# A change to a kernel

A Trainium2 kernel in raw Bass. Each change is traced through the code before it is run; then its result is given, and at the end why.

## The inputs

From the reference program:

~~~python
kernel_name = 'mk_xattn_ffn_d2_seqx_r8_7acc7f'
~~~

The reference program's inputs, by name, type and shape:

~~~text
x: float32 [8, 256, 128]
ctx_1024: float32 [8, 256, 128]
mask_Bx16xS2_ik1: int32 [8, 16, 256]
L0_xattn_Wq: float32 [128, 128]
L0_xattn_bq: float32 [128]
L0_xattn_Wk: float32 [128, 128]
L0_xattn_bk: float32 [128]
L0_xattn_Wv: float32 [128, 128]
L0_xattn_bv: float32 [128]
L0_ffn_W_router: float32 [128, 8]
L0_ffn_b_router: float32 [8]
L0_ffn_W1: float32 [8, 128, 512]
L0_ffn_b1: float32 [8, 512]
L0_ffn_W2: float32 [8, 512, 128]
L0_ffn_b2: float32 [8, 128]
L1_xattn_w_q: float32 [1024, 128]
L1_xattn_w_k: float32 [1024, 128]
L1_xattn_w_v: float32 [1024, 128]
L1_xattn_w_o: float32 [128, 1024]
L1_ffn_W_gate: float32 [128, 8]
L1_ffn_Wg: float32 [8, 128, 352]
L1_ffn_Wu: float32 [8, 128, 352]
L1_ffn_Wd: float32 [8, 352, 128]
~~~

## The kernel

This version passes the check below. Parts that the changes do not touch are left out, as marked.

~~~python
from contextlib import ExitStack
import numpy as np
import concourse.bass as bass
import concourse.mybir as mybir
from concourse.alu_op_type import AluOpType as ALU
F32, F32R, BF16 = mybir.dt.float32, mybir.dt.float32r, mybir.dt.bfloat16
I32, U32 = mybir.dt.int32, mybir.dt.uint32
ACT = mybir.ActivationFunctionType
AX = mybir.AxisListType.X
P = 128
B, S, D, H = 8, 256, 128, 16
QT = S // P
T = B * S
TT = T // P
DK0 = D // H
DK1 = 64
HB = 4
G = H // HB
M1 = H // 2
E, TOPK = 8, 2
F0, F1 = 512, 352
C0 = F0 // P
C1 = -(-F1 // P)
FP1 = C1 * P
NTILE = 40
REGION = T + P
ROWS = E * REGION + P
PAY = D + 1
NOWHERE = 5000
EPS = 1e-5
# ... lines 31 to 36 left out
_n = 0
for _name, _w in (("ident", P), ("cq", 1), ("ck", 1), ("one8", E), ("choice", TOPK * E), ("region", E),
                  ("lots", T // P), ("tile", NTILE), ("dest", TT * TOPK)):
    _c[_name] = (_n, _n + _w)
    _n += _w
CF = _n
_b = {}
_n = 0
for _name, _w in (("tri", P), ("ones", P), ("ident", P), ("causal", 2 * P), ("selq", G * P), ("selk", G * P)):
    _b[_name] = (_n, _n + _w)
    _n += _w
CB = _n
def constants():
    f = np.zeros((P, CF), np.float32)
    p = np.arange(P)
    f[:, slice(*_c["ident"])] = np.eye(P)
    f[:, _c["cq"][0]] = (p % 32 >= 16) & (p % 32 < 24)
    f[:, _c["ck"][0]] = (p % 32 >= 8) & (p % 32 < 16)
    f[:, slice(*_c["one8"])] = 1
    f[:, slice(*_c["choice"])] = np.tile(np.arange(E), TOPK)
    f[:, slice(*_c["region"])] = np.arange(E) * REGION
    f[:, slice(*_c["lots"])] = np.arange(T // P) * P
    f[:, slice(*_c["tile"])] = np.arange(NTILE)
    dest = p[:, None, None] + P * np.arange(TT)[None, :, None] + T * np.arange(TOPK)[None, None, :]
    f[:, slice(*_c["dest"])] = dest.reshape(P, -1)
    b = np.zeros((P, CB), np.float32)
    b[:, slice(*_b["tri"])] = p[:, None] < p[None, :]
    b[:, slice(*_b["ones"])] = 1
    b[:, slice(*_b["ident"])] = np.eye(P)
    b[:, slice(*_b["causal"])] = np.tile(np.where(p[None, :] > p[:, None], -MASKED1, 0), (1, 2))
    for h in range(H):
# ... lines 68 to 73 left out
def program(nc, a, out):
    xs = [nc.dram_tensor(f"dispatch{n}", (ROWS, PAY), F32, kind="Internal").ap() for n in range(2)]
    yc = [nc.dram_tensor(f"results{n}", (TOPK * T, D), F32, kind="Internal").ap() for n in range(2)]
    with ExitStack() as ctx:
        def sb(name, shape, dt=F32):
            return ctx.enter_context(nc.sbuf_tensor(name, shape, dt))
        ps = ctx.enter_context(nc.psum_tensor("ps", [P, 8, 512], F32))
# ... lines 81 to 131 left out
        before = sb("before", [1, NTILE])
# ... lines 133 to 144 left out
        def cst(name):
            return cf[:, slice(*_c[name])]
        def cstb(name):
            return cb[:, slice(*_b[name])]
        ident = cst("ident")
        maskraw = work[0:H, 8192:8192 + T].bitcast(I32).rearrange("h (b s) -> h b s", b=B)
        dest = cst("dest").rearrange("p (t c) -> p t c", c=TOPK)
# ... lines 152 to 165 left out
        w1p = ra[:, :].rearrange("p (w l n) -> p w l n", w=3, l=2)
        qt1 = work[:, 0:4096].rearrange("p (r m n) -> p r m n", r=2, m=M1)
        kt1 = work[:, 4096:8192].rearrange("p (r m n) -> p r m n", r=2, m=M1)
        v1 = work[:, 8192:12288].rearrange("p (r t n) -> p r t n", r=2, t=QT)
        p1 = work[:, 12288:13824].rearrange("p (r h n) -> p r h n", r=2, h=2)
# ... lines 171 to 179 left out
        once = """consts_in bias_in xa_in xb_in wv_in wr_in wo_in b1_in b2_in mask_in
            st_in0 st_in1 wqk_in wqk_hi he_pad wqk_split wup_split st_split w2_in wd_in
            cb_ready mask_ready v0_clear v0_ready bias_ready blank_set blank_ready slots_blank0 slots_blank1
            qk_chi v_evac a_psum a_max mt_psum qm_ready b_psum b_exp ot_psum o_rec o_mul base_set mx_clear
            s_psum s_max s_nb s_exp s_rec s_norm pt_psum pt_evac v1_evac op_psum wl_hi wl_split up_in0 up_in1 up_hi up_lo km_clear km_in0 km_in1 fin_in0 fin_in1 fin_in2 fin_in3 fin_one fin_sum out_done
            passed_sp passed_ve passed_po""".split()
        twice = dict(ctx_in0=64, ctx_in1=64, ctx_hi=B, ctx_split=B, ln_stats0=4 * B, ln_stats1=4 * B, rs_chain0=14 * B, rs_chain1=14 * B, rs_ready0=B, rs_ready1=B, xn_ready=B, xt_psum=B, x_hi=B, x_split=B,
# ... lines 187 to 194 left out
        s = {n: ctx.enter_context(nc.semaphore(n)) for n in [*once, *twice]}
        def after(l, name, count):
            return s[name], count + l * twice[name]
        block = ctx.enter_context(nc.Block())
        def settle(eng):
            eng.sem_inc(s[{nc.sync: "passed_sp", nc.vector: "passed_ve"}.get(eng, "passed_po")], 1)
        def no(b):
            return 2 * b[0] + b[1]
        def par(b):
            return b[1] % 2
        def half(b):
            return b[0] + b[1] // 2
        def off(b, d):
            return (b[0], b[1] + d)
        def tno(t):
            return 4 * t[0] + t[1]
        def tq(t):
            return t[0] + t[1] // 4
        def pipeline(eng, prologue, body, epilogue):
            prologue()
            body((0, 0), True, False)
            with eng.Fori(0, 2) as i:
                body((i, 1), True, True)
                body((i, 2), True, True)
            for k in (5, 6, 7):
                body((0, k), k < 7, True)
            epilogue((0, 7))
        def pieces(b):
            q0 = {0: 0, 5: 4, 6: 8, 7: 12}.get(no(b)) if isinstance(b[0], int) else None
            return [] if q0 is None else list(range(q0, q0 + 4))
        def piece_parts(q):
            return stage[:, q % 2, 0:F1], w_up[:, 2 * q * F1:(2 * q + 1) * F1], w_up[:, (2 * q + 1) * F1:(2 * q + 2) * F1]
        def ahead(b, d):
            return not isinstance(b[0], int) or 0 <= no(b) + d < B
        def need(eng, sem, count):
            if not (isinstance(count, int) and count <= 0):
                eng.wait_ge(sem, count)
        def batches(eng, body):
            body((0, -1))
            body((0, 0))
            with eng.Fori(0, 2) as i:
                body((i, 1))
                body((i, 2))
            for k in (5, 6, 7, 8):
                body((0, k))
# ... lines 240 to 250 left out
        def experts_of(eng, l, i):
            return eng.value_load(tile_e[0:1, l, bass.ds(i, 1)], min_val=0, max_val=8 ** 6 - 1)
        def expert(table, t, d):
            return (table >> (3 * (t[1] % 4 - d + 3))) & 7
        def live(known, d):
            return known - d >= 0 and (known < NTILE or known - d < NTILE)
        @block.sync
        def _(sp):
# ... lines 259 to 276 left out
            def context(l, c):
                sp.wait_ge(*after(l, "v_psum", (no(c) - 1) * (4 if l else 1)))
                settle(sp)
                sp.wait_ge(*after(l, "ctx_split", no(c) - 1))
                settle(sp)
                sp.dma_start(ct[:, par(c), :], a["ctxT"][:, bass.ds(no(c) * S, S)]).then_inc(s[f"ctx_in{par(c)}"], 16)
            def alone(c, hf):
                sp.wait_ge(*after(0, "qk_ready", 4 * no(c) + 1 + 2 * hf))
                settle(sp)
                need(sp, s["a_psum"], H * (no(c) - 1) + 8 * (hf + 1))
                settle(sp)
                for j in range(HB):
                    rows = slice(32 * j, 32 * j + 32)
                    dst = km[rows, 8 * hf:8 * hf + 8, :].rearrange("p (g j) n -> p g j n", g=2)[:, :, j, :]
                    sp.dma_start(dst.bitcast(F32), kb[rows, par(c), 2 * hf:2 * hf + 2, :].bitcast(F32)).then_inc(s[f"km_in{hf}"], 16)
            def body0(b):
                if ahead(b, 1):
                    alone(off(b, 1), 1)
                if ahead(b, 3):
                    context(0, off(b, 3))
                if ahead(b, 2):
                    alone(off(b, 2), 0)
# ... lines 299 to 320 left out
            def results(l, c):
                for ch in range(TOPK):
                    src = yc[l][bass.ds(ch * T + no(c) * S, S), :].rearrange("(t p) d -> p t d", p=P)
                    sp.dma_start(ybuf[:, par(c), ch, :, :], src).then_inc(s[f"y_in{par(c)}"], 16)
            def all_out(l):
                for k in range(4):
                    sp.wait_ge(*after(l, f"es_out{k}", 16 * (NTILE // 4)))
# ... lines 328 to 346 left out
        def _(pe):
            m = ps[:, 7, :]
            def transpose_x(l, c, free):
                if free:
                    pe.wait_ge(*free)
                pe.wait_ge(*after(l, "xn_ready", no(c) + 1))
                for t in range(QT):
                    tr = pe.transpose(m[:, t * P:(t + 1) * P], xn[:, par(c), t, :], ident)
                tr.then_inc(s["xt_psum"], 1)
            def project0(c, u):
# ... lines 357 to 363 left out
                else:
                    pe.wait_ge(*after(0, "qk_ready", 4 * no(c) + 4 - u))
                sel = cstb("selk" if w else "selq")[0:H, :]
                for gi in range(2):
                    g = 2 * gp + gi
                    o = ps[:, BANK0[u], gi * S:(gi + 1) * S]
                    for n, (i, j) in enumerate(((0, 0), (1, 0), (0, 1))):
                        pe.matmul(o, wqk[:, w, i, g * P:(g + 1) * P], hl[:, par(c), w, j, :], start=(n == 0), stop=False)
                    mm = pe.matmul(o, sel[:, g * P:(g + 1) * P], maskb[:, bass.ds(no(c), 1), :], start=False, stop=True)
                mm.then_inc(s["qk_psum"], 1)
            def values0(c):
                pe.wait_ge(*after(0, "qk_ready", 4 * no(c) + 3))
                for t in range(QT):
                    mm = pe.matmul(ps[:, 4, t * P:(t + 1) * P], ct[:, par(c), t * P:(t + 1) * P], wv0[:, :],
                                   start=True, stop=True)
                mm.then_inc(s["v_psum"], 1)
            def scores_q(c, h):
                g, j = divmod(h, HB)
                if h % 8 == 0:
                    pe.wait_ge(*after(0, "qk_ready", 4 * no(c) + 2 + h // 4))
                    pe.wait_ge(s[f"km_in{h // 8}"], 16 * HB * (no(c) + 1))
                need(pe, s["a_max"], H * no(c) + h - 1)
                for t in range(QT):
                    mm = pe.matmul(ps[:, h % 2, t * S:(t + 1) * S], qb[:, par(c), g, t * P:(t + 1) * P], km[:, h, :],
                                   start=True, stop=True)
                mm.then_inc(s["a_psum"], 1)
            def transpose_max(c, gp):
                pe.wait_ge(s["a_max"], H * no(c) + 8 * gp + 8)
                for t in range(QT):
                    tr = pe.transpose(m[:, t * P:(t + 1) * P], mx0[:, gp, t, :], ident)
                tr.then_inc(s["mt_psum"], 1)
            def scores_k(b, h):
                g, j = divmod(h, HB)
                if h % 8 == 0:
                    pe.wait_ge(s["qm_ready"], 2 * no(b) + h // 8 + 1)
                need(pe, s["b_exp"], H * no(b) + h - 1)
                for t in range(QT):
                    mm = pe.matmul(ps[:, 2 + h % 2, t * S:(t + 1) * S], kb[32 * j:32 * j + 32, par(b), g, t * P:(t + 1) * P],
                                   qb[32 * j:32 * j + 32, par(b), g, :], start=True, stop=True)
                mm.then_inc(s["b_psum"], 1)
            def mix0(b, g):
                pe.wait_ge(s["b_exp"], H * no(b) + HB * (g + 1))
# ... lines 406 to 409 left out
                for t in range(QT):
                    for j in range(HB):
                        h = HB * g + j
                        mm = pe.matmul(ps[32 * j:32 * j + 32, 6, (g % 2) * S:(g % 2 + 1) * S], v0[:, par(b), t, h, :],
                                       pt0[:, h % 8, t * S:(t + 1) * S], start=(t == 0), stop=(t == QT - 1),
                                       skip_group_check=True)
                mm.then_inc(s["pv_psum"], 1)
            def untranspose0(b, t):
                if t == 0:
                    pe.wait_ge(*after(0, "pv_evac", 2 * no(b) + 2))
                else:
                    pe.wait_ge(s["o_mul"], 2 * no(b) + 1)
                for g in range(G):
                    tr = pe.transpose(m[:, g * P:(g + 1) * P], ot0[:, par(b), g, t * P:(t + 1) * P], ident)
                tr.then_inc(s["ot_psum"], 1)
            def transpose_t2(l, b, free):
                if free:
                    pe.wait_ge(*free)
                pe.wait_ge(*after(l, "pay_ready", no(b) + 1))
                for t in range(QT):
                    tr = pe.transpose(m[:, t * P:(t + 1) * P], pay[:, par(b), t, 0, 0:D], ident)
                tr.then_inc(s["t2_psum"], 1)
            def logits(l, b, free):
                if free:
                    pe.wait_ge(*free)
                pe.wait_ge(*after(l, "t2_evac", no(b) + 1))
                for t in range(QT):
                    mm = pe.matmul(m[:, t * E:(t + 1) * E], xnt[:, t * P:(t + 1) * P], wr[:, l, :], start=True, stop=True)
                mm.then_inc(s["lg_psum"], 1)
            def prefix(l, b, free):
                if free:
                    pe.wait_ge(*free)
                pe.wait_ge(*after(l, "hotb_done", no(b) + 1))
                tri, ones = cstb("tri"), cstb("ones")
                pe.matmul(m[:, 0:E], tri, hotb[:, 0, :], start=True, stop=True)
                pe.matmul(m[:, E:2 * E], tri, hotb[:, 1, :], start=True, stop=False)
                pe.matmul(m[:, E:2 * E], ones, hotb[:, 0, :], start=False, stop=True)
                pe.matmul(m[:, 2 * E:3 * E], ones, hotb[:, 0, :], start=True, stop=False)
                pe.matmul(m[:, 2 * E:3 * E], ones, hotb[:, 1, :], start=False, stop=True).then_inc(s["pfx_psum"], 1)
# ... lines 449 to 457 left out
                        scores_q(c, n)
                    if n == 0 and ahead(b, 0):
                        pe.wait_ge(s["qm_ready"], 2 * no(b) + 1)
                        need(pe, *after(0, "pos_done", no(b) - 1))
                        transpose_max(b, 1)
                    if n in (0, 2) and ahead(b, 1):
                        project0(c, 2 + n // 2)
                    if n == 2 and ahead(b, -1):
                        if ahead(b, 0):
                            pe.wait_ge(s["qm_ready"], 2 * no(b) + 2)
                        else:
                            pe.wait_ge(*after(0, "pos_done", no(d)))
                        untranspose0(d, 0)
                    if n == 3 and ahead(b, -1):
                        untranspose0(d, 1)
                    if n == 4 and ahead(b, 1):
                        values0(c)
                    if n == 6 and ahead(b, 2):
                        need(pe, s["qm_ready"], 2 * no(b) + 2)
                        need(pe, s["o_mul"], 2 * no(d) + 2)
                        need(pe, *after(0, "x_split", no(c) + 1))
                        transpose_x(0, c2, None)
                    if n == 9 and ahead(b, 1):
                        if ahead(b, 2):
                            pe.wait_ge(*after(0, "x_split", no(c2) + 1))
                        else:
                            pe.wait_ge(s["o_mul"], 2 * no(d) + 2)
                        transpose_max(c, 0)
                    if n in (5, 9, 13) and ahead(b, 0):
                        mix0(b, n // 4 - 1)
                    if n == 11 and ahead(b, -1):
                        transpose_t2(0, d, (s["qm_ready"], 2 * no(c) + 1) if ahead(b, 1) else (s["o_mul"], 2 * no(d) + 2))
                    if n in (9, 11) and ahead(b, 2):
                        project0(c2, (n - 9) // 2)
                    if n == 12 and ahead(b, -1):
                        logits(0, d, None)
                    if n == 15 and ahead(b, -1):
                        prefix(0, d, None)
            transpose_x(0, (0, 0), None)
            pe.wait_ge(s["cb_ready"], 16)
            pe.wait_ge(s["wqk_split"], 1)
            pe.wait_ge(s["mask_ready"], 1)
            pe.wait_ge(s["wv_in"], 32)
            pe.wait_ge(s["wr_in"], 48)
            project0((0, 0), 0)
            project0((0, 0), 1)
            batches(pe, body0)
            def experts(l):
                pe.wait_ge(*after(l, "table_ready", 1))
                pe.wait_ge(s["up_lo" if l else "wup_split"], 2 * E if l else E)
                pe.wait_ge(s["wd_in" if l else "w2_in"], 16)
                pe.wait_ge(*after(l, "pos_done", B))
                if l == 1:
                    pe.wait_ge(s["he_pad"], 1)
                cc, ff = (C1, F1) if l else (C0, F0)
                def step(t, known, table):
                    e_up = expert(table, t, 1) if live(known, 1) else None
                    e_dn = expert(table, t, 3) if live(known, 3) else None
                    if live(known, 0):
                        pe.wait_ge(*after(l, f"xe_in{t[1] % 4}", 16 * (tq(t) + 1)))
                        if known:
                            pe.wait_ge(*after(l, "e_xlo", tno(t)))
                        pe.transpose(ps[:, 0, 0:P], xt[:, t[1] % 4, 0:D], ident).then_inc(s["e_x"], 1)
                    if live(known, 1):
                        u = off(t, -1)
                        pe.wait_ge(*after(l, "e_xlo", tno(u) + 1))
                        if known > 2:
                            pe.wait_ge(*after(l, "e_hcopy", tno(u) - 1))
                        for half_ in range(2 if l else 1):
                            bk = 1 + 2 * par(u) + half_ if l else 1 + par(u)
                            for n, (i, j) in enumerate(((0, 0), (1, 0), (0, 1))):
                                w = w_up[:, bass.ds(e_up * (ff * (4 if l else 2)) + (2 * half_ + j) * ff, ff)]
                                mm = pe.matmul(ps[:, bk, 0:ff], ex[:, par(u), i, :], w, start=(n == 0), stop=(n == 2))
                        mm.then_inc(s["e_h"], 1)
                    if live(known, 2):
                        u = off(t, -2)
                        pe.wait_ge(*after(l, "e_hcopy", tno(u) + 1))
                        if known > 3:
                            pe.wait_ge(*after(l, "e_htev", tno(u) - 1))
                        for k in range(cc):
                            tr = pe.transpose(ps[:, 5 + par(u), k * P:(k + 1) * P], he[:, par(u), k * P:(k + 1) * P], ident)
                        tr.then_inc(s["e_ht"], 1)
                    if live(known, 3):
                        u = off(t, -3)
                        pe.wait_ge(*after(l, "e_htev", tno(u) + 1))
                        if known > 3:
                            pe.wait_ge(*after(l, "e_yev", tno(u)))
                        for k in range(cc):
                            mm = pe.matmul(ps[:, 7, 0:D], ht[:, par(u), k * P:(k + 1) * P],
                                           w_dn[:, bass.ds(e_dn * (cc * D) + k * D, D)], start=(k == 0), stop=(k == cc - 1))
                        mm.then_inc(s["e_y"], 1)
                steps(pe, step, lambda i: experts_of(pe, l, i))
            experts(0)
            def project1(c, u, bank=7):
                w, mm_ = u // 4, 2 * (u % 4)
                if u == 0:
                    pe.wait_ge(*after(1, "x_split", no(c) + 1))
                if u == 4:
                    pe.wait_ge(*after(1, "ctx_split", no(c) + 1))
                for k in range(2):
                    for n, (i, j) in enumerate(((0, 0), (1, 0), (0, 1))):
                        mm = pe.matmul(ps[:, bank, k * S:(k + 1) * S], w1p[:, w, i, (mm_ + k) * P:(mm_ + k + 1) * P],
                                       hl[:, par(c), w, j, :], start=(n == 0), stop=(n == 2))
                mm.then_inc(s["qk_psum"], 1)
            def project1_after(c, u, free):
                if free:
                    pe.wait_ge(*free)
                project1(c, u)
            def values1(c, n, free, bank=7):
                t, hf = divmod(n, 2)
                pe.wait_ge(*free)
                for k, (i, j) in enumerate(((0, 0), (1, 0), (0, 1))):
                    mm = pe.matmul(ps[:, bank, :], hl[:, par(c), 1, i, t * P:(t + 1) * P], w1p[:, 2, j, hf * 512:(hf + 1) * 512],
                                   start=(k == 0), stop=(k == 2))
                mm.then_inc(s["v_psum"], 1)
            def scores1(b, pp, first):
                if pp == 0:
                    pe.wait_ge(*after(1, "qk_ready", 8 * no(b) + 8))
                if not (first and pp < 2):
                    pe.wait_ge(s["s_exp"], 8 * no(b) + pp - 1)
                for e in range(2):
                    bk = ps[:, 2 * (pp % 2) + e, :]
                    rows = slice(64 * e, 64 * e + 64)
                    pe.matmul(bk[:, 0:P], qt1[rows, par(b), pp, 0:P], kt1[rows, par(b), pp, 0:P],
                              start=True, stop=True, skip_group_check=True)
                    pe.matmul(bk[:, P:3 * P], qt1[rows, par(b), pp, P:2 * P], kt1[rows, par(b), pp, :],
                              start=False, stop=True, skip_group_check=True)
                    mm = pe.matmul(bk[:, 0:3 * P].rearrange("p (c n) -> p c n", c=3)[:, 0:3:2, :], cstb("ident"),
                                   cstb("causal").rearrange("p (c n) -> p c n", c=2), start=False, stop=True,
                                   skip_group_check=True)
                mm.then_inc(s["s_psum"], 1)
            def turn1(b, pp, first):
                n = 8 * no(b) + pp
                pe.wait_ge(s["s_norm"], n + 1)
                if not (first and pp == 0):
                    pe.wait_ge(s["pt_evac"], n)
                for e in range(2):
                    for k in range(3):
                        tr = pe.transpose(ps[:, 4 + e, k * P:(k + 1) * P], p1[:, pp % 2, e, k * P:(k + 1) * P], ident)
                tr.then_inc(s["pt_psum"], 1)
            def mix1(b, pp, first):
                n = 8 * no(b) + pp
                pe.wait_ge(s["pt_evac"], n + 1)
                if pp == 0:
                    pe.wait_ge(s["v1_evac"], 4 * no(b) + 4)
                if pp % 2 == 0 and not (first and pp == 0):
                    pe.wait_ge(*after(1, "pv_evac", 4 * no(b) + pp // 2))
                c0 = (pp % 2) * S
                for e in range(2):
                    pe.matmul(ps[64 * e:64 * e + 64, 6, c0:c0 + S], v1[:, par(b), 0, (2 * pp + e) * DK1:(2 * pp + e + 1) * DK1],
                              pt1[:, pp % 2, e, 0:S], start=True, stop=False, skip_group_check=True)
                for e in range(2):
                    mm = pe.matmul(ps[64 * e:64 * e + 64, 6, c0 + P:c0 + S],
                                   v1[:, par(b), 1, (2 * pp + e) * DK1:(2 * pp + e + 1) * DK1],
                                   pt1[:, pp % 2, e, S:3 * P], start=False, stop=True, skip_group_check=True)
                mm.then_inc(s["pv_psum"], 1)
            def output1(b, free):
                pe.wait_ge(*free)
                pe.wait_ge(*after(1, "pv_evac", 4 * no(b) + 4))
                for t in range(QT):
                    for k in range(M1):
                        mm = pe.matmul(m[:, t * P:(t + 1) * P], ot1[:, k, t * P:(t + 1) * P], wo1[:, k, :],
                                       start=(k == 0), stop=(k == M1 - 1))
                mm.then_inc(s["op_psum"], 1)
            pe.wait_ge(s["wl_split"], 3)
            pe.wait_ge(s["wo_in"], 16)
            pe.wait_ge(*after(0, "e_yev", NTILE))
            def qk(c, u):
                return after(1, "qk_ready", 8 * no(c) + u)
            def vv(c, n):
                return (s["v1_evac"], 4 * no(c) + n)
            def prologue1():
                c = (0, 0)
                transpose_x(1, c, None)
                for u in range(8):
                    project1(c, u, u)
                for n in range(4):
                    values1(c, n, qk(c, 5 + n), 4 + n)
                pe.wait_ge(*vv(c, 4))
            def body1(b, ahead, behind):
                first = no(b) == 0 if isinstance(b[0], int) else False
                c, d = off(b, 1), off(b, -1)
                for p in range(M1):
                    scores1(b, p, first)
                    if ahead:
                        if p == 0:
                            pe.wait_ge(*vv(c, 0))
                            need(pe, *after(1, "pos_done", no(d)))
                            transpose_x(1, c, None)
                        elif p < 4:
                            project1_after(c, 2 * p - 1, qk(c, 2 * p - 1))
                        elif p == 4:
                            project1_after(c, 6, after(1, "x_add", 2 * no(d) + 2) if behind else qk(c, 6))
                        elif p == 5:
                            values1(c, 0, qk(c, 8))
                        elif p == 6:
                            values1(c, 2, vv(c, 2))
                    if p == 7 and behind:
                        logits(1, d, None)
                    if p >= 2:
                        turn1(b, p - 2, first)
                    elif behind:
                        turn1(d, 6 + p, False)
                    if p == 7 and ahead:
                        values1(c, 3, after(1, "lg_done", no(d) + 1) if behind else vv(c, 3))
                    if p >= 3:
                        mix1(b, p - 3, first)
                    elif behind:
                        mix1(d, 5 + p, False)
                    if ahead:
                        if p == 0:
                            project1(c, 0)
                        elif p in (1, 2):
                            project1_after(c, 2 * p, qk(c, 2 * p))
                        elif p == 4:
                            project1_after(c, 7, qk(c, 7))
                        elif p == 5:
                            values1(c, 1, vv(c, 1))
                    if p == 3 and behind:
                        output1(d, qk(c, 6) if ahead else after(1, "pos_done", no(d)))
                    if p == 6 and behind:
                        transpose_t2(1, d, vv(c, 3) if ahead else None)
                    if p == 7 and behind:
                        prefix(1, d, vv(c, 4) if ahead else None)
            def epilogue1(b):
                mix1(b, 5, False)
                for pp in (6, 7):
                    turn1(b, pp, False)
                    mix1(b, pp, False)
                output1(b, after(1, "pos_done", no(b)))
                transpose_t2(1, b, None)
                logits(1, b, None)
                prefix(1, b, None)
            pipeline(pe, prologue1, body1, epilogue1)
            experts(1)
        @block.scalar
        def _(act):
            act.dma_start(stage[:, 0, :], a["wqk"]).then_inc(s["wqk_in"], 16)
            act.dma_start(bias0[:, :, :], a["bias0"]).then_inc(s["bias_in"], 16)
            act.dma_start(maskraw, a["mask"]).then_inc(s["mask_in"], 16)
            m = ps[:, 7, :]
            def x_high(l, c):
                act.wait_ge(*after(l, "xt_psum", no(c) + 1))
                act.activation(hl[:, par(c), 0, 0, :], m[:, 0:S], ACT.Copy).then_inc(s["x_hi"], 1)
            def low_base(c, u):
                w, gp = 1 - u % 2, u // 2
                act.wait_ge(*after(0, "qk_psum", 4 * no(c) + u + 1))
                need(act, *after(0, "qk_ready", 4 * no(c) + u))
                for gi in range(2):
                    g = 2 * gp + gi
                    ac = act.activation(chib[:, gi, :], ps[:, BANK0[u], gi * S:(gi + 1) * S], ACT.Identity,
                                        bias=bias0c[:, w, g:g + 1], scale=cst("ck" if w else "cq"))
                ac.then_inc(s["qk_chi"], 1)
            def exps0(b, h):
                act.wait_ge(s["b_psum"], H * no(b) + h + 1)
                if h % HB == 0:
                    need(act, *after(0, "pv_psum", 4 * no(b) + h // HB - 1))
                act.activation(pt0[:, h % 8, :], ps[:, 2 + h % 2, :], ACT.Exp, scale=SC0).then_inc(s["b_exp"], 1)
            def take_out0(b, hf):
                act.wait_ge(*after(0, "pv_psum", 4 * no(b) + 2 * hf + 2))
                act.activation(ot0[:, par(b), 2 * hf:2 * hf + 2, :], ps[:, 6, :].rearrange("p (g n) -> p g n", g=2),
                               ACT.Copy).then_inc(s["pv_evac"], 1)
            def t2_out(l, b):
                act.wait_ge(*after(l, "t2_psum", no(b) + 1))
                act.activation(xnt[:, :], m[:, 0:S], ACT.Copy).then_inc(s["t2_evac"], 1)
            def weight_exp(l, b):
                act.wait_ge(*after(l, "diff_done", no(b) + 1))
                act.activation(edl[:, :], dlt[:, :], ACT.Exp).then_inc(s["exp_done"], 1)
# ... lines 726 to 777 left out
            def qk_out(c, u, bank=7):
                act.wait_ge(*after(1, "qk_psum", 8 * no(c) + u + 1))
                dst = (kt1 if u // 4 else qt1)[:, par(c), 2 * (u % 4):2 * (u % 4) + 2, :]
                act.activation(dst, ps[:, bank, :].rearrange("p (k n) -> p k n", k=2), ACT.Copy).then_inc(s["qk_ready"], 1)
            def v_out(c, n, bank=7):
                t, hf = divmod(n, 2)
                act.wait_ge(*after(1, "v_psum", 4 * no(c) + n + 1))
                act.activation(v1[:, par(c), t, hf * 512:(hf + 1) * 512], ps[:, bank, :], ACT.Copy).then_inc(s["v1_evac"], 1)
            def load_piece(q):
                if q:
                    act.wait_ge(s["wl_split"] if q == 1 else s["up_lo"], 3 if q == 1 else q - 1)
                act.dma_start(stage[:, q % 2, 0:F1], a["wgu"][:, q * F1:(q + 1) * F1]).then_inc(s[f"up_in{q % 2}"], 16)
            act.wait_ge(s["wl_split"], 3)
            load_piece(0)
            def exps1(b, pp, first):
                n = 8 * no(b) + pp
                act.wait_ge(s["s_nb"], n + 1)
                if not (first and pp < 2):
                    act.wait_ge(s["pt_psum"], n - 1)
                    act.wait_ge(s["s_rec"], n - 1)
                for e in range(2):
                    bk = ps[:, 2 * (pp % 2) + e, :]
                    for t, cols in ((0, slice(0, P)), (1, slice(P, 3 * P))):
                        ac = act.activation(p1[:, pp % 2, e, cols], bk[:, cols], ACT.Exp, scale=SC1,
                                            bias=nb1[:, pp % 2, e, t:t + 1], accum_out=rs1[:, pp % 2, e, t:t + 1])
                ac.then_inc(s["s_exp"], 1)
            def take_out1(b, k, first=False):
                act.wait_ge(*after(1, "pv_psum", 8 * no(b) + 2 * k + 2))
                if k == 0 and not first:
                    act.wait_ge(s["op_psum"], no(b))
                act.activation(ot1[:, 2 * k:2 * k + 2, :], ps[:, 6, :].rearrange("p (k n) -> p k n", k=2),
                               ACT.Copy).then_inc(s["pv_evac"], 1)
            def prologue1():
                c = (0, 0)
                x_high(1, c)
                for u in range(8):
                    qk_out(c, u, u)
                for n in range(4):
                    v_out(c, n, 4 + n)
# ... lines 817 to 848 left out
            def epilogue1(b):
                take_out1(b, 2)
                take_out1(b, 3)
                t2_out(1, b)
                weight_exp(1, b)
# ... lines 854 to 861 left out
        def _(ve):
# ... lines 863 to 873 left out
            def normalise(l, c, z, dst, ready):
                ve.wait_ge(*after(l, f"rs_ready{z}", no(c) + 1))
                for t in range(QT):
                    op = ve.tensor_scalar(dst(t), tokens(c, t), mv[:, z, t, 0:1], rstd[:, z, t:t + 1], ALU.subtract, ALU.mult)
                op.then_inc(s[ready], 1)
                ve.wait_ge(*after(l, ready, no(c) + 1))
            def tokens(b, t):
                return x_sb[:, bass.ds(QT * no(b) + t, 1), :].rearrange("p a d -> p (a d)")
            def norm_in(l, c, used=True):
                if used:
                    ve.wait_ge(*after(l, "xt_psum", no(c) - 1))
                normalise(l, c, 0, lambda t: xn[:, par(c), t, :], "xn_ready")
            def norm_out(l, b, used):
                if used:
                    ve.wait_ge(*after(l, f"sent{par(b)}", 16 * QT * TOPK * half(b)))
                normalise(l, b, 1, lambda t: pay[:, par(b), t, 0, 0:D], "pay_ready")
            def x_low(l, c):
                ve.wait_ge(*after(l, "x_hi", no(c) + 1))
                ve.tensor_tensor(hl[:, par(c), 0, 1, :], m[:, 0:S], hl[:, par(c), 0, 0, :], ALU.subtract).then_inc(s["x_split"], 1)
            def qk0(c, u):
                w, gp = 1 - u % 2, u // 2
                ve.wait_ge(s["qk_chi"], 4 * no(c) + u + 1)
                for gi in range(2):
                    g = 2 * gp + gi
                    op = ve.scalar_tensor_tensor(out=(kb if w else qb)[:, par(c), g, :], in0=ps[:, BANK0[u], gi * S:(gi + 1) * S],
                                                 scalar=bias0[:, w, g:g + 1], in1=chib[:, gi, :],
                                                 op0=ALU.add, op1=ALU.subtract)
                op.then_inc(s["qk_ready"], 1)
            def values0(c):
                ve.wait_ge(*after(0, "v_psum", no(c) + 1))
                for t in range(QT):
                    op = ve.tensor_tensor(v0[:, par(c), t, :, 0:DK0], ps[:, 4, t * P:(t + 1) * P].rearrange("p (h n) -> p h n", h=H),
                                          bv_bc[:, :].rearrange("p (h n) -> p h n", h=H), ALU.add)
                op.then_inc(s["v_evac"], 1)
            def row_max(c, h):
                g, j = divmod(h, HB)
                ve.wait_ge(s["a_psum"], H * no(c) + h + 1)
                if h % 8 == 0:
                    need(ve, s["mt_psum"], 2 * no(c) - 1 + h // 8)
                ve.tensor_reduce(mx0[:, g // 2, :, 32 * j + 26 + g], ps[:, h % 2, :].rearrange("p (t n) -> p t n", t=QT), AX, ALU.max).then_inc(s["a_max"], 1)
            def place_max(c, gp):
                ve.wait_ge(s["mt_psum"], 2 * no(c) + gp + 1)
                q = qb[:, par(c), 2 * gp:2 * gp + 2, :]
                ve.scalar_tensor_tensor(out=q, in0=m[:, None, 0:S].broadcast_to([P, 2, S]), scalar=-1.0, in1=q,
                                        op0=ALU.mult, op1=ALU.add).then_inc(s["qm_ready"], 1)
# ... lines 919 to 993 left out
            def table(l):
                k = 0
                def link(op):
                    nonlocal k
                    k += 1
                    op.then_inc(s["table"], 1)
                    ve.wait_ge(*after(l, "table", k))
                one = slice(0, 1)
                ve.wait_ge(*after(l, "pos_done", B))
                ve.tensor_copy(ends_i[:, l, :], base[one, l, :]).then_inc(s["ends_ready"], 1)
# ... lines 1004 to 1058 left out
                        if has2:
                            norm_in(0, c2, ahead(b, 0))
                        if behind:
                            ve.wait_ge(*after(0, "x_add", 2 * no(d) + 2))
                            stats(0, d, 1, (0,))
                    if n == 5 and behind:
                        stats(0, d, 1, (1,))
                    if n == 7 and has2:
                        x_low(0, c2)
                    if n == 8 and has:
                        values0(c)
                    if n == 8 and has3:
                        stats(0, c3, 0, (0,))
                    if n == 9 and has3:
                        stats(0, c3, 0, (1,))
                    if n == 9 and has:
                        place_max(c, 0)
                    if n == 9 and behind:
                        norm_out(0, d, ahead(b, -3))
                    if n == 10 and has2:
                        qk0(c2, 0)
                    if n == 12:
                        if behind:
                            choose(0, d, (0,))
                        if has2:
                            qk0(c2, 1)
                        if behind:
                            choose(0, d, (1,))
                    if n == 13 and behind:
                        choose(0, d, (2,))
                        choose(0, d, (3,))
                    if n == 14:
                        if behind:
                            choose(0, d, (4,))
                            choose(0, d, (5,))
                    if n == 15 and behind:
                        if not ahead(b, 0):
                            place(0, d)
                            table(0)
                            weigh(0, d)
                        else:
                            place(0, d, (0,))
                            for k in range(3):
                                weigh(0, d, (k,))
                                place(0, d, (1 + k,))
            stats(0, (0, 0), 0)
            ve.wait_ge(s["wqk_hi"], 1)
            ve.tensor_tensor(wqk[:, :, 1, :], stage[:, 0, :].rearrange("p (w n) -> p w n", w=2), wqk[:, :, 0, :],
                             ALU.subtract).then_inc(s["wqk_split"], 1)
            norm_in(0, (0, 0), False)
            stats(0, (0, 1), 0)
            x_low(0, (0, 0))
            qk0((0, 0), 0)
            qk0((0, 0), 1)
            for n in ("wv_in", "wr_in", "v0_ready", "xb_in", "base_set"):
                ve.wait_ge(s[n], {"wv_in": 32, "wr_in": 48, "v0_ready": 1, "xb_in": 16, "base_set": 3}[n])
            batches(ve, body0)
            def experts(l):
                if l == 0:
                    ve.wait_ge(s["b1_in"], 16)
                    ve.wait_ge(s["b2_in"], 16)
                else:
                    ve.memset(he[:, :, F1:FP1], 0.0).then_inc(s["he_pad"], 1)
                def step(t, known, table):
                    e2 = expert(table, t, 2) if l == 0 and live(known, 2) else None
                    e3 = expert(table, t, 3) if l == 0 and live(known, 3) else None
                    if live(known, 0):
                        ve.wait_ge(*after(l, "e_xhi", tno(t) + 1))
                        ve.tensor_tensor(ex[:, par(t), 1, :], ps[:, 0, 0:P], ex[:, par(t), 0, :], ALU.subtract).then_inc(s["e_xlo"], 1)
                    if l == 1 and live(known, 1):
                        u = off(t, -1)
                        ve.wait_ge(*after(l, "e_hs", tno(u) + 1))
                        if known > 2:
                            ve.wait_ge(*after(l, "e_ht", tno(u) - 1))
                        ve.tensor_tensor(he[:, par(u), 0:F1], sg[:, par(u), :], ps[:, 2 + 2 * par(u), 0:F1], ALU.mult).then_inc(s["e_hcopy"], 1)
                    if live(known, 2):
                        u = off(t, -2)
                        ve.wait_ge(*after(l, "e_ht", tno(u) + 1))
                        if known > 3:
                            ve.wait_ge(*after(l, "e_y", tno(u) - 1))
                        if l == 0:
                            for k in range(C0):
                                b1 = b1t[:, bass.ds(e2, 1), k]
                                op = ve.tensor_scalar(ht[:, par(u), k * P:(k + 1) * P], ps[:, 5 + par(u), k * P:(k + 1) * P],
                                                      b1, 0.0, ALU.add, ALU.max)
                            op.then_inc(s["e_htev"], 1)
                        else:
                            ve.tensor_copy(ht[:, par(u), 0:FP1], ps[:, 5 + par(u), 0:FP1]).then_inc(s["e_htev"], 1)
                    if live(known, 3):
                        u = off(t, -3)
                        ve.wait_ge(*after(l, "e_y", tno(u) + 1))
                        if not (known < 4 or (isinstance(u[0], int) and tno(u) < 4)):
                            ve.wait_ge(*after(l, f"es_out{u[1] % 4}", 16 * tq(u)))
                        if l == 0:
                            ve.tensor_tensor(ye[:, u[1] % 4, :], ps[:, 7, 0:D], b2_bc[:, bass.ds(e3 * D, D)], ALU.add).then_inc(s["e_yev"], 1)
                        else:
                            ve.tensor_copy(ye[:, u[1] % 4, :], ps[:, 7, 0:D]).then_inc(s["e_yev"], 1)
                steps(ve, step, (lambda i: None) if l else (lambda i: experts_of(ve, l, i)))
            for w in range(3):
                ve.wait_ge(s["wl_hi"], w + 1)
                ve.tensor_tensor(w1p[:, w, 1, :], stage[:, w % 2, :], w1p[:, w, 0, :], ALU.subtract).then_inc(s["wl_split"], 1)
            experts(0)
            def combine(l, c):
                ve.wait_ge(*after(l, f"y_in{par(c)}", 32 * (half(c) + 1)))
                for ch in range(TOPK):
                    for t in range(QT):
                        w = wts[:, l, bass.ds(QT * no(c) + t, 1), ch]
                        op = ve.scalar_tensor_tensor(out=tokens(c, t), in0=ybuf[:, par(c), ch, t, :], scalar=w,
                                                     in1=tokens(c, t), op0=ALU.mult, op1=ALU.add)
                    if ch == 0:
                        op.then_inc(s["comb_one"], 1)
                        ve.wait_ge(*after(l, "comb_one", no(c) + 1))
                op.then_inc(s["comb"], 1)
                ve.wait_ge(*after(l, "comb", no(c) + 1))
            def enter1(c):
                combine(0, c)
                stats(1, c, 0)
            def row_max1(b, pp, first):
                n = 8 * no(b) + pp
                r = pp % 2
                ve.wait_ge(s["s_psum"], n + 1)
                ve.tensor_reduce(mx1[:, r, :, :], ps[:, 2 * r:2 * r + 2, 0:3 * P].rearrange("p h (c n) -> p h c n", c=3),
                                 AX, ALU.max).then_inc(s["s_max"], 1)
                ve.wait_ge(s["s_max"], 2 * n + 1)
                ve.tensor_tensor(mx1[:, r, :, 1], mx1[:, r, :, 1], mx1[:, r, :, 2], ALU.max).then_inc(s["s_max"], 1)
                ve.wait_ge(s["s_max"], 2 * n + 2)
                if not (first and pp < 2):
                    ve.wait_ge(s["s_exp"], n - 1)
                ve.tensor_scalar(nb1[:, r, :, :], mx1[:, r, :, 0:2], -SC1, None, ALU.mult).then_inc(s["s_nb"], 1)
            def recip1(b, pp, first):
                n = 8 * no(b) + pp
                r = pp % 2
                ve.wait_ge(s["s_exp"], n + 1)
                if not (first and pp < 2):
                    ve.wait_ge(s["s_norm"], n - 1)
                ve.reciprocal(rc1[:, r, :, :], rs1[:, r, :, :]).then_inc(s["s_rec"], 1)
            def pt_out(b, pp, first):
                n = 8 * no(b) + pp
                ve.wait_ge(s["pt_psum"], n + 1)
                if not (first and pp < 2):
                    ve.wait_ge(*after(1, "pv_psum", n - 1))
                ve.tensor_copy(pt1[:, pp % 2, :, :], ps[:, 4:6, 0:3 * P]).then_inc(s["pt_evac"], 1)
            def attend1(b):
                ve.wait_ge(s["op_psum"], no(b) + 1)
                for t in range(QT):
                    ve.tensor_tensor(tokens(b, t), tokens(b, t), m[:, t * P:(t + 1) * P], ALU.add).then_inc(s["x_add"], 1)
                ve.wait_ge(*after(1, "x_add", 2 * no(b) + 2))
            def body1(b, ahead, behind, more=True):
                first = no(b) == 0 if isinstance(b[0], int) else False
                c, d = off(b, 1), off(b, -1)
                for p in range(M1):
                    if p == 4 and behind:
                        attend1(d)
                    if p == 6 and behind:
                        norm_out(1, d, not (isinstance(d[0], int) and no(d) < 2))
                    if p == 0 and ahead:
                        x_low(1, c)
                    if p == 7 and behind:
                        choose(1, d, (0,))
                    row_max1(b, p, first)
                    if p >= 1:
                        recip1(b, p - 1, first)
                    elif behind:
                        recip1(d, 7, False)
                    if p == 4 and behind:
                        stats(1, d, 1)
                    if p == 7 and behind:
                        choose(1, d, range(1, 6))
                    if p >= 2:
                        pt_out(b, p - 2, first)
                    elif behind:
                        pt_out(d, 6 + p, False)
                    if p == 1 and more:
                        enter1(off(b, 2))
                    if p == 4 and more:
                        norm_in(1, off(b, 2))
                    for q in pieces(b)[p:p + 1]:
                        ve.wait_ge(s["up_hi"], q + 1)
                        st, hi, lo = piece_parts(q)
                        ve.tensor_tensor(lo, st, hi, ALU.subtract).then_inc(s["up_lo"], 1)
                    if p == 7 and behind:
                        place(1, d)
                        weigh(1, d)
            def epilogue1(b):
                recip1(b, 7, False)
                pt_out(b, 6, False)
                pt_out(b, 7, False)
                attend1(b)
                stats(1, b, 1)
                norm_out(1, b, True)
                choose(1, b)
                place(1, b)
                table(1)
                weigh(1, b)
            enter1((0, 0))
            norm_in(1, (0, 0), False)
            x_low(1, (0, 0))
            enter1((0, 1))
            norm_in(1, (0, 1), False)
            body1((0, 0), True, False)
            with ve.Fori(0, 2) as i:
                for k in (1, 2):
                    body1((i, k), True, True)
            body1((0, 5), True, True)
            body1((0, 6), True, True, False)
            body1((0, 7), False, True, False)
            epilogue1((0, 7))
            experts(1)
            for q in range(4):
                ve.wait_ge(s[f"fin_in{q}"], 16 * TOPK)
                for ch in range(TOPK):
                    for t in range(q * TT // 4, (q + 1) * TT // 4):
                        op = ve.scalar_tensor_tensor(out=x_sb[:, t, :], in0=yfin[:, ch, t, :], scalar=wts[:, 1, t, ch:ch + 1],
                                                     in1=x_sb[:, t, :], op0=ALU.mult, op1=ALU.add)
                    if ch == 0:
                        op.then_inc(s["fin_one"], 1)
                        ve.wait_ge(s["fin_one"], q + 1)
                op.then_inc(s["fin_sum"], 1)
        @block.gpsimd
        def _(po):
            po.memset(blank[:, 0:D], 0.0).then_inc(s["blank_set"], 1)
            po.memset(blank[:, D:PAY].bitcast(I32), NOWHERE).then_inc(s["blank_set"], 1)
            po.wait_ge(s["blank_set"], 2)
            po.memset(v0[:, :, :, :, :].rearrange("p r t h n -> p (r t h n)"), 0.0).then_inc(s["v0_clear"], 1)
            po.memset(km[:, :, :].rearrange("p h n -> p (h n)").bitcast(F32), 0.0).then_inc(s["km_clear"], 1)
            po.sem_inc(s["blank_ready"], 1)
            def context_split(l, c):
                po.wait_ge(*after(l, f"ctx_in{par(c)}", 16 * (half(c) + 1)))
                settle(po)
                po.tensor_copy(hl[:, par(c), 1, 0, :], ct[:, par(c), :]).then_inc(s["ctx_hi"], 1)
                po.wait_ge(*after(l, "ctx_hi", no(c) + 1))
                po.tensor_tensor(hl[:, par(c), 1, 1, :], ct[:, par(c), :], hl[:, par(c), 1, 0, :], ALU.subtract).then_inc(s["ctx_split"], 1)
            def inverse_root(l, c, z):
                n0, ch = 14 * no(c), f"rs_chain{z}"
                k = 0
                v, vh, y, t = var[:, z, :], varh[:, z, :], rstd[:, z, :], rsq[:, z, :]
                def link(op):
                    nonlocal k
                    k += 1
                    op.then_inc(s[ch], 1)
                    po.wait_ge(*after(l, ch, n0 + k))
                    settle(po)
# ... lines 1301 to 1320 left out
            def load(q, src, n):
                po.dma_start(stage[:, q % 2, 0:n], src(q)).then_inc(s[f"st_in{q % 2}"], 16)
                had[q % 2] += 1
# ... lines 1324 to 1334 left out
            def piece0(q):
                return a["w1"][:, q * F0:(q + 1) * F0]
            def pack(l, b):
                po.wait_ge(*after(l, "pay_ready", no(b) + 1))
                settle(po)
                for t in range(QT):
                    po.tensor_copy(pay[:, par(b), t, :, D].bitcast(U32),
                                   dest[:, bass.ds(QT * no(b) + t, 1), :].rearrange("p a c -> p (a c)")).then_inc(s["pay_dest"], 1)
                po.tensor_copy(pay[:, par(b), :, 1, 0:D], pay[:, par(b), :, 0, 0:D]).then_inc(s["pay_copy"], 1)
# ... lines 1344 to 1353 left out
            def sends(l, body):
                po.wait_ge(s[f"slots_blank{l}"], 16)
                body((0, 0), True, False)
                with po.Fori(0, 2) as i:
                    for k in (1, 2):
                        body((i, k), True, True)
                for b in (5, 6, 7):
                    body((0, b), b < 6, True)
# ... lines 1362 to 1393 left out
                def scatter(u):
                    po.wait_ge(*after(l, "e_dst", tno(u) + 1))
                    po.wait_ge(*after(l, "e_yev", tno(u) + 1))
                    settle(po)
                    k = u[1] % 4
                    po.indirect_dma_start(yc[l], bass.IndirectOffsetOnAxis(ap=dsti[:, k:k + 1], axis=0), ye[:, k, :], None,
                                          bounds_check=TOPK * T - 1, oob_is_err=False).then_inc(s[f"es_out{k}"], 16)
# ... lines 1401 to 1413 left out
            def norm1(b, pp):
                n = 8 * no(b) + pp
                r = pp % 2
                po.wait_ge(s["s_rec"], n + 1)
                po.tensor_tensor(p1[:, r, :, 0:P], p1[:, r, :, 0:P], rc1[:, r, :, 0:1].broadcast_to([P, 2, P]), ALU.mult)
                po.tensor_tensor(p1[:, r, :, P:3 * P], p1[:, r, :, P:3 * P], rc1[:, r, :, 1:2].broadcast_to([P, 2, 2 * P]),
                                 ALU.mult).then_inc(s["s_norm"], 1)
# ... lines 1421 to 1445 left out
_OUT = (B, S, D)
def kernel(**inputs):
# ... lines 1448 to 1453 left out
    for w, n in ((0, "q"), (1, "k")):
        for h in range(H):
            g, j = divmod(h, HB)
            for r in range(3):
                rows = slice(32 * j + DK0 * r, 32 * j + DK0 * (r + 1))
                bands[w, g, rows] = v[f"L0_xattn_b{n}"][h * DK0:(h + 1) * DK0]
                wband[w, g, rows] = v[f"L0_xattn_W{n}"][h * DK0:(h + 1) * DK0]
    bands[0, :, 25::32] = 1
    bands[1, :, 24::32] = -MASKED0
# ... lines 1463 to 1491 left out
    a = {n: nc.dram_tensor(f"in_{n}", x.shape, mybir.dt.from_np(x.dtype), kind="ExternalInput").ap() for n, x in arrays.items()}
    out = nc.dram_tensor("out_0", (T, D), F32, kind="ExternalOutput").ap()
# ... lines 1494 to 1497 left out
~~~

## The check

Each version is built for the chip and then run in the instruction-level simulator with its race detector on. The run must end, and the outputs must be finite and agree with the reference within bounds. A version can fail by a data race, a semaphore race, a deadlock, NaN or inf, wrong values, a read of memory that it has not written, or a refusal by the build. The simulator fills memory that was never written with NaN and refuses most reads of bytes that still belong to an earlier tile.

## Change 1, to the kernel above

~~~diff
--- before.py
+++ after.py
@@ -575,17 +575,19 @@
                     pe.wait_ge(*after(1, "qk_ready", 8 * no(b) + 8))
                 if not (first and pp < 2):
                     pe.wait_ge(s["s_exp"], 8 * no(b) + pp - 1)
+                banks = [ps[:, 2 * (pp % 2) + e, :] for e in range(2)]
+                head = [slice(64 * e, 64 * e + 64) for e in range(2)]
                 for e in range(2):
-                    bk = ps[:, 2 * (pp % 2) + e, :]
-                    rows = slice(64 * e, 64 * e + 64)
-                    pe.matmul(bk[:, 0:P], qt1[rows, par(b), pp, 0:P], kt1[rows, par(b), pp, 0:P],
-                              start=True, stop=True, skip_group_check=True)
-                    pe.matmul(bk[:, P:3 * P], qt1[rows, par(b), pp, P:2 * P], kt1[rows, par(b), pp, :],
+                    pe.matmul(banks[e][:, 0:3 * P].rearrange("p (c n) -> p c n", c=3)[:, 0:3:2, :], cstb("ident"),
+                              cstb("causal").rearrange("p (c n) -> p c n", c=2), start=True, stop=True,
+                              skip_group_check=True)
+                for e in range(2):
+                    pe.matmul(banks[e][:, 0:P], qt1[head[e], par(b), pp, 0:P], kt1[head[e], par(b), pp, 0:P],
                               start=False, stop=True, skip_group_check=True)
-                    mm = pe.matmul(bk[:, 0:3 * P].rearrange("p (c n) -> p c n", c=3)[:, 0:3:2, :], cstb("ident"),
-                                   cstb("causal").rearrange("p (c n) -> p c n", c=2), start=False, stop=True,
-                                   skip_group_check=True)
-                mm.then_inc(s["s_psum"], 1)
+                done = [pe.matmul(banks[e][:, P:3 * P], qt1[head[e], par(b), pp, P:2 * P], kt1[head[e], par(b), pp, :],
+                                  start=False, stop=True, skip_group_check=True) for e in range(2)]
+                done[0].then_inc(s["s_psum"], 1)
+                done[1].then_inc(s["s_psum"], 1)
             def turn1(b, pp, first):
                 n = 8 * no(b) + pp
                 pe.wait_ge(s["s_norm"], n + 1)
@@ -1176,7 +1178,7 @@
             def row_max1(b, pp, first):
                 n = 8 * no(b) + pp
                 r = pp % 2
-                ve.wait_ge(s["s_psum"], n + 1)
+                ve.wait_ge(s["s_psum"], 2 * (n + 1))
                 ve.tensor_reduce(mx1[:, r, :, :], ps[:, 2 * r:2 * r + 2, 0:3 * P].rearrange("p h (c n) -> p h c n", c=3),
                                  AX, ALU.max).then_inc(s["s_max"], 1)
                 ve.wait_ge(s["s_max"], 2 * n + 1)
~~~

### Trace

1. The diff, in order.
   - `scores1`, setup: `banks` holds views of PSUM banks 2*(pp%2) and 2*(pp%2)+1, and `head` holds the row slices 0:64 and 64:128.
   - `scores1`, first loop: the mask matmul (`ident` by `causal`, column blocks 0 and 2) moves to the front with `start=True`.
   - `scores1`, second loop: the score matmul into columns 0:128 now has `start=False`.
   - `scores1`, comprehension: the score matmuls into columns 128:384 come last and keep `start=False`.
   - `scores1`, signals: `s_psum` gets one increment from each of the two last matmuls, where it had one per call.
   - `row_max1`: the wait goes from `n + 1` to `2 * (n + 1)`.

2. The mask matmul as opener. For pp=0, e=0 the bank is 0 and the output is `[:, 0:3:2, :]`, so columns 0:128 and 256:384, 256 in all. The stationary operand `ident` has 128 columns, so all 128 partitions and four quadrants are written. The Trainium skill's PSUM page says a `first_mm` matmul clears the bits of the whole 2 KiB bank on the quadrants it writes, whichever bytes it writes. It also says that a strided output sets bits only on the columns it addresses. After the opener, bits are set on 0:128 and 256:384 and clear on 128:256.

3. Columns 0:128 next. `qt1[head[e], par(b), pp, 0:P]` against `kt1[..., 0:P]` has K=64 and M=128, with `start=False`. The bits are set, so scores add to the mask. Result: mask plus score, the same sum as before.

4. Columns 128:384 last. Could block 1 (128:256) add to data of two calls earlier? The same bank was used at pp-2 and its bits were set there. The opener of this call cleared them all, and the strided output did not set block 1. The score therefore overwrites block 1 and adds onto the mask in block 2. Query tile 1 against keys 0:128 carries no mask, and against keys 128:256 it carries the causal triangle. That agrees with the old result.

5. Does opening bank 1 disturb bank 0? The order is mask bank 0, mask bank 1, 0:128 in bank 0, 0:128 in bank 1, 128:384 in bank 0, 128:384 in bank 1. The zero region is one bank, so the second opener clears only bank 1. For odd pp the banks are 2 and 3 and the same holds. No accumulation group is left open in a bank when a second `start=True` reaches it.

6. Rounding. The mask is 0 or `-MASKED1` in bf16 times an identity, so it arrives as the stored value. Its constant is on a left-out line, but the same bytes entered the sum before. Unmasked elements become 0 + score, which is the score. Masked ones become -M + score instead of score + -M. If the score arrives in one accumulating write, the two are equal. Any difference from several internal writes would stay in masked elements, whose exponential is governed by the same large negative term.

7. Row tiles. The scores with rows 0:64 write only the even bank and those with rows 64:128 only the odd bank. The skill warns about different row tiles in one bank at once. The neighbours e=0 and e=1 are now back to back on different row halves, so they can overlap, but into different banks. The mask matmuls use all 128 rows. The mask for bank 1 (all rows) stands between the mask for bank 0 and the first row-tiled matmul, and the TensorE page says matmuls start and complete in program order. No pair of distinct half-row tiles meets in one bank.

8. Reuse of the banks by the earlier first write. Both waits, `qk_ready` at 8*no(b)+8 for pp=0 and `s_exp` at 8*no(b)+pp-1, still precede every matmul of the call. For b=(0,0), pp=0 and 1 skip the `s_exp` wait. In the prologue, banks 0 to 7 were filled by `project1(c, u, u)` and drained by `qk_out`. Eight `qk_ready` increments mean that banks 0 to 3 have been read. `values1` uses banks 4 to 7. For n=2 the wait is `s_exp` >= 1, so the exponentials of n=0 have finished in banks 0 and 1. They themselves waited for `s_nb` 1, which follows the row maximum of n=0. For n=63 the wait is `s_exp` >= 62, which covers n=61 on banks 2 and 3. Starting with the mask opens no gap.

9. Counting `s_psum`. Call n adds two: n=0 reaches 2 and the wait is 2; n=1 reaches 4 against 4. For b=(1,1) in the rolled loop, no(b)=3, n=24..31, totals 50..64, waits 50..64. At the end n=63 gives 128 against 128. The loop runs the same body on both engines, so each trip adds 32 for two batches. `s_psum` is in `once`, and layer 0 has no printed use of it.

10. Can the `s_psum` wait pass too early? Value 2n+2 needs the second increment of call n. Both increments come from TensorE, whose matmuls complete in program order, so `done[0]` lands before `done[1]`, and call n+1 lands after both. At 2n+1 VectorE still waits, so it does not read bank 2r+1 half written. When it passes, all six matmuls of the call have completed, `done[1]` being the last. Each increment is attached to the matmul itself, as the skill demands. Call n+1 may add before VectorE looks, which only raises the value.

11. Is another wait tied to the old count? The printed `exps1` waits on `s_nb`, not on `s_psum`, and its reads of the banks follow `row_max1` through `s_nb` n+1. `turn1`, `norm1` and `recip1` use other semaphores. The scalar and gpsimd bodies are partly left out; no printed line there names `s_psum`.

12. Deadlock. PE at n waits for `s_exp` n-1; ScalarE waits for `s_nb`, and VectorE for 2(n+1) increments, which PE gives without a further wait inside the call. The cycle is the same as before and opens at n=0.

13. Legality. The mask output is 256 fp32 columns and the second scores 256, both within one bank. Operand start partitions are 0 and 64, as before. `done[0].then_inc` is attached after `done[1]` has been traced, but it acts on its own returned instruction and one increment each is ordinary. The comprehension's names `banks`, `head`, `b` and `pp` are all in the function's scope.

14. Weighing. No fault has been found. The riskiest new access is the accumulate into columns 128:256 without a start flag after a strided opener. It is closed by `start=True` on the mask matmul, which clears the whole bank and sets bits only on blocks 0 and 2. The doubled signal is matched by `2 * (n + 1)`. The remaining doubt is an unseen use of `s_psum` or a builder rule on the flags. The forecast is a pass.

Verdict before the run: it passes the check (chance of passing: 91 in 100).

### Result

The version passed the check. It also gave the right result on a Trainium2 chip.

## Why change 1 passed

A near version failed with a data race:

~~~text
PsumBankConflict: PSUM bank conflict (core 0): PE WRITE(ps) and the earlier PE WRITE(ps) both use PSUM bank 0, partitions 0-31, and nothing orders them: the earlier instruction is PE instruction #1771 and engine PE is only synchronized with PE instructions through #1766. PSUM collision: two Tensor Engine matmuls from different row tiles (stationary operands at SBUF partitions 0 and 64, tiling mode 64x128) write the same PSUM bank quadrant (partitions 0-127 and 0-127) without ordering. The PE array runs different row tiles of one tiling mode concurrently; on trn2 this is NRT error 1004 (PSUM_COLLISION) at 4 or more fp32 columns per matmul and silently wrong sums at 1-2 columns.
[cut]
~~~

From that version to this one:

~~~diff
--- before.py
+++ after.py
@@ -579,16 +579,14 @@
                 head = [slice(64 * e, 64 * e + 64) for e in range(2)]
                 for e in range(2):
+                    pe.matmul(banks[e][:, 0:3 * P].rearrange("p (c n) -> p c n", c=3)[:, 0:3:2, :], cstb("ident"),
+                              cstb("causal").rearrange("p (c n) -> p c n", c=2), start=True, stop=True,
+                              skip_group_check=True)
+                for e in range(2):
                     pe.matmul(banks[e][:, 0:P], qt1[head[e], par(b), pp, 0:P], kt1[head[e], par(b), pp, 0:P],
-                              start=True, stop=True, skip_group_check=True)
-                for e in range(2):
-                    pe.matmul(banks[e][:, P:3 * P], qt1[head[e], par(b), pp, P:2 * P], kt1[head[e], par(b), pp, :],
                               start=False, stop=True, skip_group_check=True)
-                for n in range(2):
-                    for e in range(2):
-                        rows = head[(e + n) % 2]
-                        mm = pe.matmul(banks[e][:, 0:3 * P].rearrange("p (c n) -> p c n", c=3)[:, 0:3:2, :], cstb("ident")[rows, :],
-                                       cstb("causal")[rows, :].rearrange("p (c n) -> p c n", c=2), start=False, stop=True,
-                                       skip_group_check=True)
-                mm.then_inc(s["s_psum"], 1)
+                done = [pe.matmul(banks[e][:, P:3 * P], qt1[head[e], par(b), pp, P:2 * P], kt1[head[e], par(b), pp, :],
+                                  start=False, stop=True, skip_group_check=True) for e in range(2)]
+                done[0].then_inc(s["s_psum"], 1)
+                done[1].then_inc(s["s_psum"], 1)
             def turn1(b, pp, first):
                 n = 8 * no(b) + pp
@@ -1181,5 +1179,5 @@
                 n = 8 * no(b) + pp
                 r = pp % 2
-                ve.wait_ge(s["s_psum"], n + 1)
+                ve.wait_ge(s["s_psum"], 2 * (n + 1))
                 ve.tensor_reduce(mx1[:, r, :, :], ps[:, 2 * r:2 * r + 2, 0:3 * P].rearrange("p h (c n) -> p h c n", c=3),
                                  AX, ALU.max).then_inc(s["s_max"], 1)
~~~

The risk is two 64-row stationary operands at different start partitions writing one PSUM bank quadrant with nothing ordering them. Here `head[e]` is paired with `banks[e]` in both score matmuls. Rows 0:64 write only banks 0 and 2, and rows 64:128 only banks 1 and 3. The mask matmul takes `cstb("ident")` whole, so it uses all 128 rows and is not one of two 64-row tiles.

The near version split the mask with `rows = head[(e + n) % 2]` and `cstb("ident")[rows, :]`. Bank 0 then received rows 0:64 (scores, and the mask at n=0) and rows 64:128 (the mask at n=1, e=0). The message names bank 0, stationary operands at partitions 0 and 64, and mode 64x128. The later instruction is likely that n=1, e=0 mask; the message does not tie #1771 to a line. The rule is in the message and in the Trainium skill's PSUM page: different row tiles must not write one bank at the same time.

The sums also hold. The opener with `start=True` clears the whole bank and sets bits on columns 0:128 and 256:384 only. Scores then add there and overwrite 128:256. Two increments per call match `2 * (n + 1)`.

The trace in hindsight. The forecast was right. Step 7 decided it: it matched each row half to its own bank and noted the full-row mask, which is exactly where the near version broke. Steps 2 to 4 closed the accumulation risk, and steps 9 and 10 the signal count. Recounted: n=24 to 31 gives waits 50 to 64, n=63 gives 128, and one loop trip adds 32. Steps 6 and 11 rested partly on left-out lines (`MASKED1`, parts of the scalar and gpsimd bodies). The pass settles the doubt about an unseen use of `s_psum` and about a builder rule on the flags. The chip run gave the right result as well.

To carry over. When matmuls into one PSUM bank are reordered or split along the contraction rows, list for each bank the start partition and row count of every stationary operand and the output partitions, and check that two different row tiles of one tiling mode never meet in one quadrant of it unordered. When the opener is strided, also check which columns have their bits set.
